# A change to a kernel

A Trainium2 kernel in Tile. Each change is traced through the code before it is run; then its result is given, and at the end why.

## The reference

~~~python
import numpy as np
import jax
import jax.numpy as jnp
def _softmax(x, axis=-1):
    return jax.nn.softmax(x, axis=axis)
def _gelu(x):
    return jax.nn.gelu(x, approximate=True)
def _silu(x):
    return jax.nn.silu(x)
def _sigmoid(x):
    return jax.nn.sigmoid(x)
def _layernorm(x, axis=-1, eps=1e-05):
    m = jnp.mean(x, axis=axis, keepdims=True)
    v = jnp.var(x, axis=axis, keepdims=True)
    return (x - m) / jnp.sqrt(v + eps)
def _scatter_add(tgt, idx, src, axis=0):
    return tgt.at[idx].add(src)
def _segment_sum(src, seg, n):
    return jax.ops.segment_sum(src, seg, n)
kernel_name = 'mk_cond_resid_d1_seqx_r2_bba3f0'
def setup_inputs(seed: int=0):
    np.random.seed(seed)
    _w = jnp.asarray
    def _rec_inputs():
        import jax
        import jax.numpy as jnp
        _rk = jax.random.key(seed)
        x = -0.000125 + 0.9999 * jax.random.normal(jax.random.fold_in(_rk, 1), (16, 512, 512), jnp.float32)
        _lenS = 512 - jax.random.randint(jax.random.fold_in(_rk, 7), (16,), 0, max(1, 512 // 4) + 1, jnp.int32)
        _lenS2 = 512 - jax.random.randint(jax.random.fold_in(_rk, 8), (16,), 0, max(1, 512 // 4) + 1, jnp.int32)
        cond_1024 = -0.00493535 + 1.00056 * jax.random.normal(jax.random.fold_in(_rk, 11), (16, 512), jnp.float32)
        return (x, cond_1024)
    x, cond_1024 = _rec_inputs()
    def _L0_cond_setup():
        import jax, jax.numpy as jnp
        import numpy as np
        import math
        N, T, D, H = (64, 256, 512, 512)
        key = jax.random.key(seed)
        k1, k2, k3, k4 = jax.random.split(key, 4)
        x = jax.random.normal(k1, (N, T, D), dtype=jnp.float32)
        h0 = jax.random.normal(k2, (N, H), dtype=jnp.float32)
        Wx = jax.random.normal(k3, (D, 4 * H), dtype=jnp.float32) / math.sqrt(D)
        Wh = jax.random.normal(k4, (H, 4 * H), dtype=jnp.float32) / math.sqrt(H)
        b = jnp.zeros((4 * H,), dtype=jnp.float32)
        return {'x': x, 'h0': h0, 'Wx': Wx, 'Wh': Wh, 'b': b}
    _L0_cond_all = _L0_cond_setup()
    _L0_cond_in = {k: v for k, v in _L0_cond_all.items() if k in ('Wx', 'Wh', 'b')}
    del _L0_cond_all
    return {'x': x, 'cond_1024': cond_1024, 'L0_cond_Wx': _L0_cond_in['Wx'], 'L0_cond_Wh': _L0_cond_in['Wh'], 'L0_cond_b': _L0_cond_in['b']}
def reference(x, cond_1024, L0_cond_Wx, L0_cond_Wh, L0_cond_b):
    import jax
    import jax.numpy as jnp
    def _L0_cond_ref(x, h0, Wx, Wh, b):
        import jax, jax.numpy as jnp
        import numpy as np
        import math
        N, T, D, H = (64, 256, 512, 512)
        Hdim = h0.shape[1]
        xW = jnp.einsum('ntd,dg->ntg', x, Wx) + b
        def step(carry, xw_t):
            prev_h, prev_c = carry
            a = xw_t + prev_h @ Wh
            i = jax.nn.sigmoid(a[:, :Hdim])
            f = jax.nn.sigmoid(a[:, Hdim:2 * Hdim])
            o = jax.nn.sigmoid(a[:, 2 * Hdim:3 * Hdim])
            g = jnp.tanh(a[:, 3 * Hdim:])
            next_c = f * prev_c + i * g
            next_h = o * jnp.tanh(next_c)
            return ((next_h, next_c), next_h)
        c0 = jnp.zeros_like(h0)
        _, hs = jax.lax.scan(step, (h0, c0), jnp.swapaxes(xW, 0, 1))
        return jnp.swapaxes(hs, 0, 1)
    x = x + _L0_cond_ref(x, cond_1024, L0_cond_Wx, L0_cond_Wh, L0_cond_b)
    return x
_drawn_inputs = setup_inputs
def setup_inputs(seed=0):
    import zlib
    import numpy as np
    out = dict(_drawn_inputs(seed))
    spreads = {'L0_cond_b': (0.0, 0.1)}
    factors = {}
    for name, (base, spread) in spreads.items():
        noise = np.random.default_rng([zlib.crc32(name.encode()), seed]).standard_normal(out[name].shape)
        drawn = base * np.exp(spread * noise) if base else spread * noise
        out[name] = jnp.asarray(drawn.astype(out[name].dtype))
    for name, factor in factors.items():
        out[name] = (out[name] * factor).astype(out[name].dtype)
    return out
~~~

## The kernel

This version passes the check below.

~~~python
from contextlib import ExitStack
import concourse.bass as bass
import concourse.tile as tile
from concourse import mybir
from concourse._compat import with_exitstack
FP = mybir.dt.float32
FR = mybir.dt.float32r
AF = mybir.ActivationFunctionType
ALU = mybir.AluOpType
PSUM = bass.MemoryType.PSUM
P = 128
Q = 32
TB = 8
XB = 8
@with_exitstack
def lstm_residual(ctx: ExitStack, tc: tile.TileContext, x, h0, wx, wh, b, out):
    nc = tc.nc
    N, T, D = x.shape
    H = h0.shape[1]
    NJ = H // P
    NK = D // P
    G = 4
    U = P // 2
    GU = G * U
    NB = T // TB
    NS = T // XB
    S2 = Q // N
    TP = TB // S2
    assert D == H and NJ * Q == P and TB * N == P and S2 * N == Q and T % XB == 0 and XB % TB == 0
    const = ctx.enter_context(tc.tile_pool(name="const", bufs=1))
    xsp = ctx.enter_context(tc.tile_pool(name="xsp", bufs=2))
    xtp = ctx.enter_context(tc.tile_pool(name="xtp", bufs=2))
    xwp = ctx.enter_context(tc.tile_pool(name="xwp", bufs=2))
    outp = ctx.enter_context(tc.tile_pool(name="outp", bufs=2))
    state = ctx.enter_context(tc.tile_pool(name="state", bufs=2))
    work = ctx.enter_context(tc.tile_pool(name="work", bufs=2))
    dram = ctx.enter_context(tc.tile_pool(name="dram", bufs=3, space=bass.MemoryType.DRAM))
    p_gate = ctx.enter_context(tc.tile_pool(name="p_gate", bufs=1, space=PSUM))
    p_xw = ctx.enter_context(tc.tile_pool(name="p_xw", bufs=2, space=PSUM))
    wxh = const.tile([P, NK, NJ, G * P], FR, tag="wxh", name="wxh")
    wxl = const.tile([P, NK, NJ, G * P], FR, tag="wxl", name="wxl")
    wh_sb = const.tile([P, NK, 2, NJ, GU], FP, tag="wh", name="wh_sb")
    b_sb = const.tile([P, NJ, G * P], FP, tag="b", name="b_sb")
    xs = {}
    def load_xs(s):
        xs[s] = xsp.tile([P, XB // S2, P], FP, tag="xs", name=f"xs_{s}")
        for j in range(NJ):
            for r in range(S2):
                p0 = j * Q + r * N
                nc.sync.dma_start(
                    out=xs[s][p0 : p0 + N],
                    in_=x[:, s * XB + r : (s + 1) * XB : S2, j * P : (j + 1) * P],
                )
    xr = [const.tile([P, XB, P], FP, tag=f"xr{i}", name=f"xr{i}") for i in range(2)]
    def load_xr(s):
        for j in range(NJ):
            nc.sync.dma_start(
                out=xr[s % 2][j * Q : j * Q + N],
                in_=x[:, s * XB : (s + 1) * XB, j * P : (j + 1) * P],
            )
    xwn = [const.tile([P, TB, 2, GU], FP, tag=f"xwn{i}", name=f"xwn{i}") for i in range(2)]
    load_xs(0)
    def load_w(w, c):
        st = xwp.tile([P, G * H], FP, tag="xwt", name=f"st_{w.tensor.name}_{c}")
        for j in range(NJ):
            eng = (nc.sync, nc.scalar)[j % 2]
            eng.dma_start(
                out=st[j * Q : (j + 1) * Q], in_=w[j * P + c * Q : j * P + (c + 1) * Q]
            )
        return st.rearrange("p (g a u) -> p g a u", g=G, u=U)
    for c in range(NK):
        src = load_w(wx, c)
        dh = wxh[:, c].rearrange("p j (h g u) -> p g (j h) u", h=2, g=G)
        dl = wxl[:, c].rearrange("p j (h g u) -> p g (j h) u", h=2, g=G)
        nc.scalar.copy(dh, src)
        nc.vector.tensor_tensor(dl, src, dh, ALU.subtract)
    for c in range(NK):
        src = load_w(wh, c).rearrange("p g (j h) u -> p h g j u", h=2)
        for h in range(2):
            nc.vector.tensor_copy(wh_sb[:, c, h].rearrange("p j (g u) -> p g j u", g=G), src[:, h])
    bv = b.rearrange("(o g a u) -> o g a u", o=1, g=G, u=U)
    for g in range(G):
        nc.scalar.dma_start(
            out=b_sb.rearrange("p j (h g u) -> p g (j h) u", h=2, g=G)[:, g],
            in_=bv[:, g].to_broadcast([P, 2 * NJ, U]),
        )
    for i in range(2):
        nc.vector.memset(xr[i], 0.0)
        nc.vector.memset(xwn[i], 0.0)
    load_xr(0)
    hst = state.tile([P, P], FP, tag="h", name="h_init")
    nc.vector.memset(hst, 0.0)
    for j in range(NJ):
        nc.scalar.dma_start(out=hst[j * Q : j * Q + N], in_=h0[:, j * P : (j + 1) * P])
    cst = []
    for h in range(2):
        c0 = state.tile([P, U], FP, tag=f"c{h}", name=f"c_init{h}")
        nc.vector.memset(c0, 0.0)
        cst.append(c0)
    zero = const.tile([P, GU], FP, tag="zero", name="zero")
    nc.vector.memset(zero, 0.0)
    gates = [
        [p_gate.tile([P, GU], FP, tag=f"g{h}{i}", name=f"gates{h}{i}") for i in range(2)]
        for h in range(2)
    ]
    for h in range(2):
        for i in range(2):
            for j in range(NJ):
                nc.tensor.matmul(
                    gates[h][i][j * Q : (j + 1) * Q],
                    lhsT=zero[:, 0:Q],
                    rhs=zero,
                    start=True,
                    stop=True,
                )
    xT, xhi, xlo, xwt, xwd = {}, {}, {}, {}, {}
    pxw = [None]
    def split_x1(blk):
        xT[blk] = xtp.tile([P, NK, P], FP, tag="xT", name=f"xT_{blk}")
        nc.vector.transpose(
            xT[blk].rearrange("p c (t m) -> p t c m", m=Q),
            xs[blk].rearrange("p t (c u) -> p t c u", u=Q),
        )
        xhi[blk] = xtp.tile([P, NK, P], FR, tag="xhi", name=f"xhi_{blk}")
        nc.scalar.copy(xhi[blk], xT[blk])
    def split_x2(blk):
        xlo[blk] = xtp.tile([P, NK, P], FR, tag="xlo", name=f"xlo_{blk}")
        nc.vector.tensor_tensor(xlo[blk], xT[blk], xhi[blk], ALU.subtract)
    def project(blk, part):
        j, half = divmod(part, 2)
        if half == 0:
            pxw[0] = p_xw.tile([P, G * P], FP, tag="pxw", name=f"pxw_{blk}_{j}")
        prods = [(xhi[blk], wxh), (xhi[blk], wxl), (xlo[blk], wxh)]
        todo = [(c, i) for c in range(NK) for i in range(3)]
        n = len(todo)
        for m in range(half * n // 2, (half + 1) * n // 2):
            c, i = todo[m]
            a, w = prods[i]
            nc.tensor.matmul(
                pxw[0], lhsT=a[:, c], rhs=w[:, c, j], start=(m == 0), stop=(m == n - 1)
            )
        def evac(ps=pxw[0]):
            if j == 0:
                xwt[blk] = xwp.tile([P, NJ, G * P], FP, tag="xwt", name=f"xwt_{blk}")
            nc.vector.tensor_tensor(xwt[blk][:, j], ps, b_sb[:, j], ALU.add)
            if j == NJ - 1:
                xwd[blk] = dram.tile([TB, N, NJ, G * P], FP, tag="xwd", name=f"xwd_{blk}")
                nc.sync.dma_start(
                    out=xwd[blk].rearrange("t n j g -> (t n) j g"), in_=xwt[blk]
                )
        return evac if half == 1 else None
    def fetch(blk):
        for j in range(NJ):
            nc.sync.dma_start(
                out=xwn[blk % 2][j * Q : j * Q + N].rearrange("n t h g -> n t (h g)"),
                in_=xwd[blk].rearrange("t n j g -> j n t g")[j],
            )
    def seed(t, h):
        nc.scalar.copy(gates[h][t % 2], xwn[t // TB % 2][:, t % TB, h])
    def make_hT(hst, h, t):
        hT = state.tile([P, 2, Q], FP, tag=f"hT{h}", name=f"hT{h}_{t}")
        nc.vector.transpose(
            hT.rearrange("p c m -> p (c m)"), hst[:, h * U : (h + 1) * U]
        )
        return hT
    hT = [make_hT(hst, h, -1) for h in range(2)]
    load_xs(1)
    for blk in range(2):
        split_x1(blk)
        split_x2(blk)
        for part in range(TB):
            evac = project(blk, part)
            if evac is not None:
                evac()
        fetch(blk)
    load_xs(2)
    split_x1(2)
    split_x2(2)
    for t in range(2):
        for h in range(2):
            seed(t, h)
    def products(t, h, kh, hT):
        g = gates[h][t % 2]
        for cc in range(2):
            for j in range(NJ):
                nc.tensor.matmul(
                    g[j * Q : (j + 1) * Q],
                    lhsT=hT[kh][:, cc],
                    rhs=wh_sb[:, 2 * kh + cc, h, j],
                    start=False,
                    stop=(kh == 1 and cc == 1),
                    skip_group_check=True,
                )
    def gates_act(t, h):
        g = gates[h][t % 2]
        s_if = work.tile([P, 2 * U], FP, tag=f"s_if{h}", name=f"s_if{h}_{t}")
        nc.scalar.activation(s_if, g[:, 0 : 2 * U], AF.Sigmoid)
        t_g = work.tile([P, U], FP, tag=f"t_g{h}", name=f"t_g{h}_{t}")
        nc.scalar.activation(t_g, g[:, 3 * U : 4 * U], AF.Tanh)
        s_o = work.tile([P, U], FP, tag=f"s_o{h}", name=f"s_o{h}_{t}")
        nc.scalar.activation(s_o, g[:, 2 * U : 3 * U], AF.Sigmoid)
        return s_if, t_g, s_o
    def cell(t, h, s_if, t_g):
        fc = work.tile([P, U], FP, tag=f"fc{h}", name=f"fc{h}_{t}")
        nc.vector.tensor_tensor(fc, s_if[:, U : 2 * U], cst[h], ALU.mult)
        ig = work.tile([P, U], FP, tag=f"ig{h}", name=f"ig{h}_{t}")
        nc.vector.tensor_tensor(ig, s_if[:, 0:U], t_g, ALU.mult)
        cst[h] = state.tile([P, U], FP, tag=f"c{h}", name=f"c{h}_{t}")
        nc.vector.tensor_tensor(cst[h], fc, ig, ALU.add)
        t_c = work.tile([P, U], FP, tag=f"t_c{h}", name=f"t_c{h}_{t}")
        nc.scalar.activation(t_c, cst[h], AF.Tanh)
        return t_c
    ctx.enter_context(
        tc.manual_schedule(
            engines={mybir.EngineType.PE, mybir.EngineType.DVE, mybir.EngineType.Activation}
        )
    )
    ob = None
    for t in range(T):
        blk, ti = divmod(t, TB)
        nb = blk + 2
        if ti == 0 and blk + 3 < NB:
            load_xs(blk + 3)
        for kh, h in ((0, 0), (0, 1), (1, 0), (1, 1)):
            products(t, h, kh, hT)
        evac = project(nb, ti) if nb < NB else None
        hst = state.tile([P, P], FP, tag="h", name=f"h_{t}")
        hT = [None, None]
        def finish_h(h, s_o, t_c):
            nc.vector.tensor_tensor(hst[:, h * U : (h + 1) * U], s_o, t_c, ALU.mult)
            if t + 1 < T:
                hT[h] = make_hT(hst, h, t)
        acts = gates_act(t, 0)
        t_c = cell(t, 0, *acts[:2])
        s_o = acts[2]
        acts = gates_act(t, 1)
        finish_h(0, s_o, t_c)
        t_c = cell(t, 1, *acts[:2])
        finish_h(1, acts[2], t_c)
        if t + 2 < T:
            for h in range(2):
                seed(t + 2, h)
        if ti == 0:
            ob = outp.tile([P, XB, P], FP, tag="ob", name=f"ob_{t}")
        nc.vector.tensor_tensor(ob[:, ti], hst, xr[blk % 2][:, ti], ALU.add)
        if evac is not None:
            evac()
        if blk + 3 < NB:
            if ti == TB - 4:
                split_x1(blk + 3)
            if ti == TB - 2:
                split_x2(blk + 3)
        if ti == TB - 1 and nb < NB:
            fetch(nb)
        if ti == 0 and blk + 1 < NB:
            load_xr(blk + 1)
        if ti == TB - 1:
            for j in range(NJ):
                nc.sync.dma_start(
                    out=out[:, t + 1 - XB : t + 1, j * P : (j + 1) * P],
                    in_=ob[j * Q : j * Q + N],
                )
_INS = ["x", "cond_1024", "L0_cond_Wx", "L0_cond_Wh", "L0_cond_b"]
_OUTS = [((16, 512, 512), "float32")]
def kernel(**inputs):
    import numpy as _np
    import concourse.bacc as _bacc
    import concourse.tile as _tile
    from concourse import mybir as _mybir
    from concourse.bass_utils import run_bass_kernel_spmd as _run
    nc = _bacc.Bacc("TRN2", target_bir_lowering=False, num_devices=1)
    arrays, args = {}, []
    for name in _INS:
        a = _np.ascontiguousarray(inputs[name])
        arrays[f"in_{name}_dram"] = a
        args.append(nc.dram_tensor(f"in_{name}_dram", a.shape, _mybir.dt.from_np(a.dtype), kind="ExternalInput").ap())
    for i, (shape, dtype) in enumerate(_OUTS):
        dt = _mybir.dt.from_np(_np.dtype(dtype))
        args.append(nc.dram_tensor(f"out_{i}_dram", shape, dt, kind="ExternalOutput").ap())
    with _tile.TileContext(nc) as tc:
        lstm_residual(tc, *args)
    r = _run(nc, [arrays], core_ids=[0])
    got = tuple(r.results[0][f"out_{i}_dram"] for i in range(len(_OUTS)))
    return got[0]
~~~

## The check

Each version is built for the chip and then run in the instruction-level simulator with its race detector on. The run must end, and the outputs must be finite and agree with the reference within bounds. A version can fail by a data race, a semaphore race, a deadlock, NaN or inf, wrong values, a read of memory that it has not written, or a refusal by the build. The simulator fills memory that was never written with NaN and refuses most reads of bytes that still belong to an earlier tile. Tile gives a tile its slot at its first write; tiles of one tag take their slots in the order in which the code first writes them, while other ready work may be reordered; a deadlock over slots is found when the kernel is built.

## Change 1, to the kernel above

~~~diff
--- before.py
+++ after.py
@@ -11,6 +11,7 @@
 P = 128
 Q = 32
 TB = 8
+LA = 14
 XB = 8
 @with_exitstack
 def lstm_residual(ctx: ExitStack, tc: tile.TileContext, x, h0, wx, wh, b, out):
@@ -36,15 +37,36 @@
     work = ctx.enter_context(tc.tile_pool(name="work", bufs=2))
     dram = ctx.enter_context(tc.tile_pool(name="dram", bufs=3, space=bass.MemoryType.DRAM))
     p_gate = ctx.enter_context(tc.tile_pool(name="p_gate", bufs=1, space=PSUM))
-    p_xw = ctx.enter_context(tc.tile_pool(name="p_xw", bufs=2, space=PSUM))
-    wxh = const.tile([P, NK, NJ, G * P], FR, tag="wxh", name="wxh")
-    wxl = const.tile([P, NK, NJ, G * P], FR, tag="wxl", name="wxl")
-    wh_sb = const.tile([P, NK, 2, NJ, GU], FP, tag="wh", name="wh_sb")
-    b_sb = const.tile([P, NJ, G * P], FP, tag="b", name="b_sb")
+    p_xw = ctx.enter_context(tc.tile_pool(name="p_xw", bufs=NJ, space=PSUM))
+    ctx.enter_context(
+        tc.manual_schedule(
+            engines={
+                mybir.EngineType.PE,
+                mybir.EngineType.DVE,
+                mybir.EngineType.Activation,
+                mybir.EngineType.SP,
+            }
+        )
+    )
+    wxh = const.tile([P, NK, G * H], FR, tag="wxh", name="wxh")
+    wxl = const.tile([P, NK, G * H], FR, tag="wxl", name="wxl")
+    wh_sb = const.tile([P, NK, G * H], FP, tag="wh", name="wh_sb")
+    wxh_j = wxh.rearrange("p c (g j w) -> p c j g w", g=G, j=NJ)
+    wxl_j = wxl.rearrange("p c (g j w) -> p c j g w", g=G, j=NJ)
+    wh_j = wh_sb.rearrange("p c (g j h u) -> p c h j g u", g=G, j=NJ, h=2)
+    b_sb = const.tile([P, G * H], FP, tag="b", name="b_sb")
+    b_j = b_sb.rearrange("p (g j w) -> p j g w", g=G, j=NJ)
+    def load_w(dst, w, c, g0=0, g1=G, j0=0, j1=NJ):
+        f = slice(g0 * H, g1 * H)
+        nc.sync.dma_start(
+            out=dst[j0 * Q : j1 * Q, c, f],
+            in_=w.rearrange("(j c u) f -> c j u f", c=NK, u=Q)[c, j0:j1, :, f],
+        )
     xs = {}
-    def load_xs(s):
-        xs[s] = xsp.tile([P, XB // S2, P], FP, tag="xs", name=f"xs_{s}")
-        for j in range(NJ):
+    def load_xs(s, js=range(NJ)):
+        if s not in xs:
+            xs[s] = xsp.tile([P, XB // S2, P], FP, tag="xs", name=f"xs_{s}")
+        for j in js:
             for r in range(S2):
                 p0 = j * Q + r * N
                 nc.sync.dma_start(
@@ -58,63 +80,10 @@
                 out=xr[s % 2][j * Q : j * Q + N],
                 in_=x[:, s * XB : (s + 1) * XB, j * P : (j + 1) * P],
             )
-    xwn = [const.tile([P, TB, 2, GU], FP, tag=f"xwn{i}", name=f"xwn{i}") for i in range(2)]
-    load_xs(0)
-    def load_w(w, c):
-        st = xwp.tile([P, G * H], FP, tag="xwt", name=f"st_{w.tensor.name}_{c}")
-        for j in range(NJ):
-            eng = (nc.sync, nc.scalar)[j % 2]
-            eng.dma_start(
-                out=st[j * Q : (j + 1) * Q], in_=w[j * P + c * Q : j * P + (c + 1) * Q]
-            )
-        return st.rearrange("p (g a u) -> p g a u", g=G, u=U)
-    for c in range(NK):
-        src = load_w(wx, c)
-        dh = wxh[:, c].rearrange("p j (h g u) -> p g (j h) u", h=2, g=G)
-        dl = wxl[:, c].rearrange("p j (h g u) -> p g (j h) u", h=2, g=G)
-        nc.scalar.copy(dh, src)
-        nc.vector.tensor_tensor(dl, src, dh, ALU.subtract)
-    for c in range(NK):
-        src = load_w(wh, c).rearrange("p g (j h) u -> p h g j u", h=2)
-        for h in range(2):
-            nc.vector.tensor_copy(wh_sb[:, c, h].rearrange("p j (g u) -> p g j u", g=G), src[:, h])
-    bv = b.rearrange("(o g a u) -> o g a u", o=1, g=G, u=U)
-    for g in range(G):
-        nc.scalar.dma_start(
-            out=b_sb.rearrange("p j (h g u) -> p g (j h) u", h=2, g=G)[:, g],
-            in_=bv[:, g].to_broadcast([P, 2 * NJ, U]),
-        )
-    for i in range(2):
-        nc.vector.memset(xr[i], 0.0)
-        nc.vector.memset(xwn[i], 0.0)
-    load_xr(0)
-    hst = state.tile([P, P], FP, tag="h", name="h_init")
-    nc.vector.memset(hst, 0.0)
-    for j in range(NJ):
-        nc.scalar.dma_start(out=hst[j * Q : j * Q + N], in_=h0[:, j * P : (j + 1) * P])
-    cst = []
-    for h in range(2):
-        c0 = state.tile([P, U], FP, tag=f"c{h}", name=f"c_init{h}")
-        nc.vector.memset(c0, 0.0)
-        cst.append(c0)
-    zero = const.tile([P, GU], FP, tag="zero", name="zero")
-    nc.vector.memset(zero, 0.0)
-    gates = [
-        [p_gate.tile([P, GU], FP, tag=f"g{h}{i}", name=f"gates{h}{i}") for i in range(2)]
-        for h in range(2)
-    ]
-    for h in range(2):
-        for i in range(2):
-            for j in range(NJ):
-                nc.tensor.matmul(
-                    gates[h][i][j * Q : (j + 1) * Q],
-                    lhsT=zero[:, 0:Q],
-                    rhs=zero,
-                    start=True,
-                    stop=True,
-                )
+    xwn = [const.tile([P, TB, G * P], FP, tag=f"xwn{i}", name=f"xwn{i}") for i in range(2)]
     xT, xhi, xlo, xwt, xwd = {}, {}, {}, {}, {}
-    pxw = [None]
+    pxw = {}
+    prods = [(xhi, wxh_j), (xlo, wxh_j), (xhi, wxl_j)]
     def split_x1(blk):
         xT[blk] = xtp.tile([P, NK, P], FP, tag="xT", name=f"xT_{blk}")
         nc.vector.transpose(
@@ -126,56 +95,147 @@
     def split_x2(blk):
         xlo[blk] = xtp.tile([P, NK, P], FR, tag="xlo", name=f"xlo_{blk}")
         nc.vector.tensor_tensor(xlo[blk], xT[blk], xhi[blk], ALU.subtract)
+    def bank(blk, j):
+        pxw[j] = p_xw.tile([P, G * P], FP, tag="pxw", name=f"pxw_{blk}_{j}")
+    def product(blk, j, c, i):
+        a, w = prods[i]
+        nc.tensor.matmul(
+            pxw[j],
+            lhsT=a[blk][:, c],
+            rhs=w[:, c, j],
+            start=(c == 0 and i == 0),
+            stop=(c == NK - 1 and i == 2),
+        )
+    def add_bias(blk, j):
+        if j == 0:
+            xwt[blk] = xwp.tile([P, NJ, G * P], FP, tag="xwt", name=f"xwt_{blk}")
+            xwd[blk] = dram.tile([TB, N, NJ, G * P], FP, tag="xwd", name=f"xwd_{blk}")
+        nc.vector.tensor_tensor(
+            xwt[blk][:, j].rearrange("p (g w) -> p g w", g=G),
+            pxw[j].rearrange("p (g w) -> p g w", g=G),
+            b_j[:, j],
+            ALU.add,
+        )
     def project(blk, part):
         j, half = divmod(part, 2)
         if half == 0:
-            pxw[0] = p_xw.tile([P, G * P], FP, tag="pxw", name=f"pxw_{blk}_{j}")
-        prods = [(xhi[blk], wxh), (xhi[blk], wxl), (xlo[blk], wxh)]
+            bank(blk, j)
         todo = [(c, i) for c in range(NK) for i in range(3)]
         n = len(todo)
-        for m in range(half * n // 2, (half + 1) * n // 2):
-            c, i = todo[m]
-            a, w = prods[i]
-            nc.tensor.matmul(
-                pxw[0], lhsT=a[:, c], rhs=w[:, c, j], start=(m == 0), stop=(m == n - 1)
-            )
-        def evac(ps=pxw[0]):
-            if j == 0:
-                xwt[blk] = xwp.tile([P, NJ, G * P], FP, tag="xwt", name=f"xwt_{blk}")
-            nc.vector.tensor_tensor(xwt[blk][:, j], ps, b_sb[:, j], ALU.add)
-            if j == NJ - 1:
-                xwd[blk] = dram.tile([TB, N, NJ, G * P], FP, tag="xwd", name=f"xwd_{blk}")
-                nc.sync.dma_start(
-                    out=xwd[blk].rearrange("t n j g -> (t n) j g"), in_=xwt[blk]
-                )
-        return evac if half == 1 else None
-    def fetch(blk):
-        for j in range(NJ):
-            nc.sync.dma_start(
-                out=xwn[blk % 2][j * Q : j * Q + N].rearrange("n t h g -> n t (h g)"),
-                in_=xwd[blk].rearrange("t n j g -> j n t g")[j],
-            )
+        for c, i in todo[half * n // 2 : (half + 1) * n // 2]:
+            product(blk, j, c, i)
+    def put(blk, t0, t1, j0=0, j1=NJ):
+        nc.sync.dma_start(
+            out=xwd[blk].rearrange("t n j g -> (t n) j g")[t0 * N : t1 * N, j0:j1],
+            in_=xwt[blk][t0 * N : t1 * N, j0:j1],
+        )
+    def fetch(blk, t0, t1, j):
+        nc.sync.dma_start(
+            out=xwn[blk % 2][j * Q : j * Q + N, t0:t1],
+            in_=xwd[blk].rearrange("t n j g -> j n t g")[j, :, t0:t1],
+        )
     def seed(t, h):
-        nc.scalar.copy(gates[h][t % 2], xwn[t // TB % 2][:, t % TB, h])
+        nc.scalar.copy(
+            gates[h][t % 2].rearrange("p (g u) -> p g u", g=G),
+            xwn[t // TB % 2][:, t % TB].rearrange("p (g h u) -> p h g u", g=G, h=2)[:, h],
+        )
     def make_hT(hst, h, t):
         hT = state.tile([P, 2, Q], FP, tag=f"hT{h}", name=f"hT{h}_{t}")
         nc.vector.transpose(
             hT.rearrange("p c m -> p (c m)"), hst[:, h * U : (h + 1) * U]
         )
         return hT
-    hT = [make_hT(hst, h, -1) for h in range(2)]
-    load_xs(1)
-    for blk in range(2):
-        split_x1(blk)
-        split_x2(blk)
-        for part in range(TB):
-            evac = project(blk, part)
-            if evac is not None:
-                evac()
-        fetch(blk)
+    def ahead(blk, part):
+        if part % 2:
+            add_bias(blk, part // 2)
+        if part == TB - 2 and blk + 1 < NB:
+            split_x1(blk + 1)
+        if part == TB - 1 and blk + 1 < NB:
+            split_x2(blk + 1)
+        if part == TB - 1 and blk + 2 < NB:
+            load_xs(blk + 2)
+        if part == TB - 1:
+            put(blk, 0, TB)
+            for j in range(NJ):
+                fetch(blk, 0, TB, j)
+    ones = const.tile([1, P], FP, tag="ones", name="ones")
+    brow = xwp.tile([1, G * H], FP, tag="xwt", name="brow")
+    warm = const.tile([1, 1], FP, tag="warm", name="warm")
+    h_in = state.tile([P, P], FP, tag="h", name="h_in")
+    cst = [state.tile([P, U], FP, tag=f"c{h}", name=f"c_init{h}") for h in range(2)]
+    nc.vector.memset(ones, 1.0)
+    nc.vector.memset(h_in, 0.0)
+    for h in range(2):
+        nc.vector.memset(cst[h], 0.0)
+    for pad in xr + xwn:
+        nc.gpsimd.memset(pad, 0.0)
+    raw = wh_sb
+    nc.sync.dma_start(out=brow, in_=b.rearrange("(o f) -> o f", o=1))
+    load_xs(0, range(1))
+    load_w(raw, wx, 0)
+    load_xs(0, range(1, NJ))
+    load_w(raw, wx, 1)
+    load_w(raw, wx, 2, 0, G // 2)
+    load_w(raw, wx, 2, G // 2, G)
+    load_xs(1, range(NJ // 2))
+    load_w(raw, wx, 3, 0, G // 2)
+    load_w(raw, wx, 3, G // 2, G)
+    load_xs(1, range(NJ // 2, NJ))
+    load_w(wh_sb, wh, 0)
+    for j in range(NJ):
+        nc.sync.dma_start(out=h_in[j * Q : j * Q + N], in_=h0[:, j * P : (j + 1) * P])
+    load_w(wh_sb, wh, 1)
+    load_w(wh_sb, wh, 2, j1=NJ - 1)
+    banks = [p_gate.tile([P, H], FP, tag=f"g{i}", name=f"gates{i}") for i in range(G)]
+    gates = [[banks[2 * h + i][:, :GU] for i in range(2)] for h in range(2)]
+    nc.scalar.activation(warm, ones[:, 0:1], AF.Sigmoid)
+    for g in range(G):
+        nc.tensor.matmul(
+            banks[g], lhsT=ones, rhs=brow[:, g * H : (g + 1) * H], start=True, stop=True
+        )
+    def copy_bias(g):
+        nc.scalar.copy(b_sb[:, g * H : (g + 1) * H], banks[g])
+    raws = [(0, 0, G), (1, 0, G), (2, 0, 2), (2, 2, G), (3, 0, 2), (3, 2, G)]
+    def split_hi(c, g0, g1):
+        f = slice(g0 * H, g1 * H)
+        nc.scalar.copy(wxh[:, c, f], raw[:, c, f])
+    def split_lo(c, g0, g1):
+        f = slice(g0 * H, g1 * H)
+        nc.vector.tensor_tensor(wxl[:, c, f], raw[:, c, f], wxh[:, c, f], ALU.subtract)
+    split_hi(*raws[0])
+    split_x1(0)
+    split_lo(*raws[0])
+    split_x2(0)
+    for i, r in enumerate(raws[1:]):
+        if i < G:
+            copy_bias(i)
+        split_hi(*r)
+        split_lo(*r)
+    for j in range(NJ):
+        bank(0, j)
+    for c in range(NK):
+        for i in (0, 2, 1) if c == 0 else (0, 1, 2):
+            for j in range(NJ):
+                product(0, j, c, i)
+    split_x1(1)
+    split_x2(1)
+    for j in range(NJ):
+        add_bias(0, j)
+    hT = [make_hT(h_in, h, -1) for h in range(2)]
+    for j in range(NJ):
+        put(0, 0, TB // 2, j, j + 1)
+    for j in range(NJ):
+        fetch(0, 0, TB // 2, j)
+    load_w(wh_sb, wh, 2, j0=NJ - 1)
+    load_w(wh_sb, wh, 3)
+    load_xr(0)
+    put(0, TB // 2, TB)
     load_xs(2)
-    split_x1(2)
-    split_x2(2)
+    for j in range(NJ):
+        fetch(0, TB // 2, TB, j)
+    for part in range(LA - TB):
+        project(1, part)
+        ahead(1, part)
     for t in range(2):
         for h in range(2):
             seed(t, h)
@@ -186,7 +246,7 @@
                 nc.tensor.matmul(
                     g[j * Q : (j + 1) * Q],
                     lhsT=hT[kh][:, cc],
-                    rhs=wh_sb[:, 2 * kh + cc, h, j],
+                    rhs=wh_j[:, 2 * kh + cc, h, j],
                     start=False,
                     stop=(kh == 1 and cc == 1),
                     skip_group_check=True,
@@ -210,20 +270,14 @@
         t_c = work.tile([P, U], FP, tag=f"t_c{h}", name=f"t_c{h}_{t}")
         nc.scalar.activation(t_c, cst[h], AF.Tanh)
         return t_c
-    ctx.enter_context(
-        tc.manual_schedule(
-            engines={mybir.EngineType.PE, mybir.EngineType.DVE, mybir.EngineType.Activation}
-        )
-    )
     ob = None
     for t in range(T):
         blk, ti = divmod(t, TB)
-        nb = blk + 2
-        if ti == 0 and blk + 3 < NB:
-            load_xs(blk + 3)
+        nb, part = divmod(t + LA, TB)
         for kh, h in ((0, 0), (0, 1), (1, 0), (1, 1)):
             products(t, h, kh, hT)
-        evac = project(nb, ti) if nb < NB else None
+        if nb < NB:
+            project(nb, part)
         hst = state.tile([P, P], FP, tag="h", name=f"h_{t}")
         hT = [None, None]
         def finish_h(h, s_o, t_c):
@@ -243,15 +297,8 @@
         if ti == 0:
             ob = outp.tile([P, XB, P], FP, tag="ob", name=f"ob_{t}")
         nc.vector.tensor_tensor(ob[:, ti], hst, xr[blk % 2][:, ti], ALU.add)
-        if evac is not None:
-            evac()
-        if blk + 3 < NB:
-            if ti == TB - 4:
-                split_x1(blk + 3)
-            if ti == TB - 2:
-                split_x2(blk + 3)
-        if ti == TB - 1 and nb < NB:
-            fetch(nb)
+        if nb < NB:
+            ahead(nb, part)
         if ti == 0 and blk + 1 < NB:
             load_xr(blk + 1)
         if ti == TB - 1:
~~~

### Trace

1. The hunks, in order.
   - `LA = 14` is new.
   - `p_xw` goes from 2 to `NJ` = 4 buffers.
   - `manual_schedule` moves to the top and gains SP.
   - `wxh`, `wxl`, `wh_sb` and `b_sb` take a flat `G * H` layout, read through views `wxh_j`, `wxl_j`, `wh_j`, `b_j`.
   - `load_w` becomes one SP DMA straight into a destination, and `load_xs` gains `js`.
   - The old staging through tag `xwt`, the copies into `wh_sb`, the bias broadcast, `zero` and the priming matmuls go.
   - `xwn` becomes `[P, TB, G * P]`. `project` is divided into `bank`, `product`, `add_bias`, `put`, `fetch` and `ahead`.
   - The prologue is new: `ones`, `brow`, `warm`, `h_in`, `raw = wh_sb`, four full gate banks, a bias made by K=1 matmuls, the splits, block 0, and six parts of block 1.
   - The time loop runs 14 parts ahead. `products` reads `wh_j`.

2. PSUM: four `banks` of `[P, 512]` fp32 take one bank each, and `pxw` with four buffers takes four. The total is 8 of 8. `p_gate` had four tags before, so this fits exactly.

3. Row layout of `load_w`: `"(j c u) f -> c j u f"` gives row j*128 + c*32 + u, placed at partition j*32 + u. `split_x1` puts feature j*128 + c*32 + u of x at partition j*32 + u of `xT[:, c]`. The contraction rows match. Source `[4, 32, f]` and destination `[128, f]` hold equal counts in the same order. Whether the builder demands equal shapes is not visible, and no verdict is placed on it.

4. Column layout: flat index g*512 + j*128 + h*64 + u. `wxh_j` yields `p c j g w`, so `pxw[j]` has columns (g, w). `b_j[:, j]` matches it. `seed` splits w into (h, u) and writes (g, u) into 256 columns, and `wh_j[:, c, h, j]` gives (g, u). The gate slices i, f, o, g stay at multiples of U = 64. This agrees with the reference.

5. Is the accumulation state right without `zero`? `nc.tensor.matmul(banks[g], lhsT=ones, rhs=brow[...], start=True, stop=True)` writes 128 partitions by 512 columns, so all the bits are set. The Trainium skill's PSUM page says that ScalarE writes leave the bits alone, so a later `start=False` product adds onto the seeded values. `copy_bias(i)` runs for i = 0..3 over the five entries of `raws[1:]`, so all four bias parts are copied before the seeds overwrite the banks.

6. Block 0 products: for c = 0 the order (0, 2, 1) begins with i == 0, which carries start. The last product per bank is c = 3, i = 2, which carries stop. Each j has its own bank, so the interleaved groups do not clear each other.

7. The weights: who writes `raw` before `split_hi` reads it? `raw = wh_sb` makes no new tile, so both names are the same 32 KiB per partition. The traced writes are:
   - `load_w(raw, wx, 0)`, then `load_w(raw, wx, 1)`, then chunk 2 in two halves, then chunk 3 in two halves.
   - `load_w(wh_sb, wh, 0)`, which writes `wh_sb[0:128, 0, 0:2048]`, exactly the bytes of the first load.
   - `load_w(wh_sb, wh, 1)`, which covers chunk 1.
   - `load_w(wh_sb, wh, 2, j1=NJ - 1)`, which covers partitions 0..95 of chunk 2.
   
   No reader of `raw` stands between the wx loads and these. The first reader is `split_hi(*raws[0])`, further down after `banks`, the warm activation and the bias matmuls.

8. Could the dependency tracking give the split the earlier contents? Tile records read-after-write and write-after-write in the order in which the code issues them. The wh load of chunk 0 is ordered after the wx load of chunk 0, and `nc.scalar.copy(wxh[:, c, f], raw[:, c, f])` comes after both, so it waits for the latest writer, the wh DMA. SP is under manual schedule, so its order is the code's order as well. Nothing moves the wh load behind the split. An order that preserves wx would require the split calls to be traced before the wh loads, and they are not.

9. Numbers: `wxh[:, 0]` + `wxl[:, 0]` becomes Wh chunk 0, since `split_lo` reads the same overwritten bytes. Chunk 1 likewise becomes Wh. Chunk 2 is Wh on partitions 0..95 and Wx on 96..127, because `load_w(wh_sb, wh, 2, j0=NJ - 1)` is traced after the splits. Chunk 3 is Wx, because `load_w(wh_sb, wh, 3)` also comes after them. So 128 + 128 + 96 = 352 of 512 contraction rows use the wrong matrix. Wx and Wh are independent draws of equal scale, so the preactivations differ at order 1 from t = 0. The values remain finite through sigmoid and tanh.

10. Do the late loads hurt `wh_sb` itself? Chunk 2 rows 96..127 and chunk 3 arrive after their split readers and before `products`. The recurrent weights end correct, so only the input projection is wrong.

11. Slots: `brow` takes an `xwt` slot, `xwt_0` the other, and `xwt_1` follows the bias matmuls. These precede the block 0 products on PE, so no cycle forms. `xs_2` takes the slot of `xs_0`, read by `split_x1(0)` earlier on DVE. The SP waits in `put` and `fetch` concern only earlier code.

12. Loop trips: t = 0 gives (1, 6), which splits `xs_2`. t = 1 gives (1, 7), which puts and fetches block 1, and seed 8 is read at t = 6. t = 9 fetches block 2 into `xwn[0]`, last read at t = 5, before seed 16 at t = 14. The last projected part is at t = 497, (63, 7), ahead of seed 504 at t = 502. All parts are covered.

13. Padding: `nc.gpsimd.memset(pad, 0.0)` covers `xr` and `xwn`, and `h_in` and `cst` are memset, so no unwritten lanes are read.

14. Weighing: space, banks, slots and the accumulation bits hold. One fault is certain on every schedule: `split_hi` and `split_lo` read `raw` after wh has replaced most of wx. The accesses are ordered and fully written, so neither a race nor an unwritten read is expected. The forecast is a run that ends with finite outputs that are plainly wrong.

Verdict before the run: it gives wrong values (chance of passing: 4 in 100).

### Result

The version gave wrong values.

~~~text
output 0 (16, 512, 512): relative error 2.408e-01 (under 2e-2 is asked for); farthest at (1, 92, 308): 1.7694998979568481 for 0.25363022089004517
~~~

## Trying a fix

Steps 7 to 9 found it: relative error 2.408e-01 against 2e-2, with the finite 1.7694998979568481 for 0.25363022089004517 at (1, 92, 308), fits `split_hi` and `split_lo` reading Wh. The three early `wh` loads must be issued after both splits.

~~~diff
--- before.py
+++ after.py
@@ -182,9 +182,6 @@
     load_w(raw, wx, 3, G // 2, G)
     load_xs(1, range(NJ // 2, NJ))
-    load_w(wh_sb, wh, 0)
     for j in range(NJ):
         nc.sync.dma_start(out=h_in[j * Q : j * Q + N], in_=h0[:, j * P : (j + 1) * P])
-    load_w(wh_sb, wh, 1)
-    load_w(wh_sb, wh, 2, j1=NJ - 1)
     banks = [p_gate.tile([P, H], FP, tag=f"g{i}", name=f"gates{i}") for i in range(G)]
     gates = [[banks[2 * h + i][:, :GU] for i in range(2)] for h in range(2)]
@@ -212,4 +209,7 @@
         split_hi(*r)
         split_lo(*r)
+    load_w(wh_sb, wh, 0)
+    load_w(wh_sb, wh, 1)
+    load_w(wh_sb, wh, 2, j1=NJ - 1)
     for j in range(NJ):
         bank(0, j)
~~~

Every split is now issued while `raw` holds Wx, and each moved load waits for its readers. SP reaches those loads after all wx, xs and h0 loads, which feed the splits, so no cycle arises. No tile is added and no space changes. The remaining risk is a second numeric fault hidden by the first; layouts, bias copies and seeds traced clean, so a pass is expected. Chance of passing: 92 in 100.

The patched version passed the check.

The run confirms that with the three loads below the loop the outputs agree, and that no second fault shows in the check; the patched version was not run on a chip. The patch cures the fault. The forecast's "all wx, xs and h0 loads, which feed the splits" is false: `load_xs(2)` comes later, and h0 fills `h_in`. That no cycle arises still holds, because the splits that the moved loads wait for need only loads that SP issues earlier.

## Why change 1 failed

The deciding rule comes from the code together with Tile's program-order dependencies: a read gets the last write issued before it, and a later write waits for earlier reads. Before the change `load_w` staged each chunk in its own `st` tile, apart from `wh_sb`.

A chip would give wrong values too, because the ordered instructions themselves carry the wrong data (not run).

The trace in hindsight. The forecast was right. Step 7 decided it by placing the first reader after the Wh loads, and step 8 closed the possibility that tracking would still deliver Wx. The sum in step 9 recounts correctly. Step 3 left open whether the builder accepts the `[4, 32, f]` source against a `[128, f]` destination; the run reached its outputs and the patched version keeps that `load_w`, so the doubt is settled. The trace named no second fault, and the patched version's run showed none.

To carry over. When a change stages data in a tile that another name also fills, list every write and read of those bytes in code order and check that every read of a staged value is issued before the load that replaces it; Tile's ordering protects the order written, not the one intended.
